# A change to a kernel

A Trainium2 kernel in raw Bass for eight cores. Each change is traced through the code before it is run; then its result is given, and at the end why.

## The inputs

From the reference program:

~~~python
kernel_name = 'mk_conv_seq_d4_conv_nhwc192_r2_8e08f4'
~~~

The reference program's inputs, by name, type and shape, before any split over the cores:

~~~text
x: float32 [16, 56, 56, 96]
L0_conv_norm1_gamma: float32 [96]
L0_conv_norm1_beta: float32 [96]
L0_conv_qkv_w: float32 [96, 288]
L0_conv_qkv_b: float32 [288]
L0_conv_proj_w: float32 [96, 96]
L0_conv_proj_b: float32 [96]
L0_conv_rel_bias_table: float32 [225, 6]
L0_conv_norm2_gamma: float32 [96]
L0_conv_norm2_beta: float32 [96]
L0_conv_mlp_w1: float32 [96, 384]
L0_conv_mlp_b1: float32 [384]
L0_conv_mlp_w2: float32 [384, 96]
L0_conv_mlp_b2: float32 [96]
L1_conv_W1: float32 [32, 96]
L1_conv_b1: float32 [32]
L1_conv_W2: float32 [32, 32]
L1_conv_b2: float32 [32]
L1_conv_mask_token: float32 [8, 32]
L1_conv_Wh: float32 [9216, 32]
L1_conv_bh: float32 [9216]
L1_conv_Wd: float32 [32, 96]
L1_conv_bd: float32 [32]
L1_conv_Wu: float32 [96, 32]
L1_conv_bu: float32 [96]
L2_conv_W1: float32 [32, 96]
L2_conv_b1: float32 [32]
L2_conv_W2: float32 [32, 32]
L2_conv_b2: float32 [32]
L2_conv_mask_token: float32 [8, 32]
L2_conv_Wh: float32 [9216, 32]
L2_conv_bh: float32 [9216]
L2_conv_Wd: float32 [32, 96]
L2_conv_bd: float32 [32]
L2_conv_Wu: float32 [96, 32]
L2_conv_bu: float32 [96]
L3_conv_norm1_g: float32 [96]
L3_conv_norm1_b: float32 [96]
L3_conv_qkv_w: float32 [96, 288]
L3_conv_qkv_b: float32 [288]
L3_conv_rpb_table: float32 [169, 6]
L3_conv_proj_w: float32 [96, 96]
L3_conv_proj_b: float32 [96]
L3_conv_norm2_g: float32 [96]
L3_conv_norm2_b: float32 [96]
L3_conv_fc1_w: float32 [96, 384]
L3_conv_fc1_b: float32 [384]
L3_conv_fc2_w: float32 [384, 96]
L3_conv_fc2_b: float32 [96]
~~~

## The kernel

This version passes the check below. Parts that the changes do not touch are left out, as marked.

~~~python
from contextlib import ExitStack
import math
import numpy as np
import concourse.bass as bass
import concourse.mybir as mybir
F32 = mybir.dt.float32
ALU = mybir.AluOpType
ACT = mybir.ActivationFunctionType
AX = mybir.AxisListType
CORES = 8
P = 128
C = 96
BATCH, SIDE = 16, 56
IMAGES = BATCH // CORES
HEADS = 6
HEAD_DIM = C // HEADS
HIDDEN = 4 * C
SLOTS = HEADS // 2
TILES = 4
SLOT = 64
LN_EPS = 1e-5
DMA = 16
HALO = 3
# ... lines 24 to 36 stand in the diff
    def tiles(self, j):
        return min(TILES, self.windows - TILES * j)
    def place(self, j, t):
        row, col = divmod(self.order[TILES * j + t], self.across)
        return row * self.window, col * self.window
    def runs(self, j):
        kinds = [self.kind_of_window(self.order[TILES * j + t]) for t in range(self.tiles(j))]
        cuts = [0] + [t for t in range(1, len(kinds)) if kinds[t] != kinds[t - 1]] + [len(kinds)]
        return [(kinds[a], a, b) for a, b in zip(cuts, cuts[1:])]
# ... lines 46 to 52 left out
class Constants:
    def __init__(self, nc, ctx):
        self.ident = ctx.enter_context(nc.sbuf_tensor("ident", [P, P], F32))
        self.ones = ctx.enter_context(nc.sbuf_tensor("ones", [P, 512], F32))
        self.minus_half = ctx.enter_context(nc.sbuf_tensor("minus_half", [P, 2, TILES], F32))
        self.cleared = nc.alloc_semaphore("ident_cleared")
    def make(self, pool):
        pool.memset(self.ident[:, :], 0.0).then_inc(self.cleared, 1)
# ... lines 61 to 65 left out
class SwinWeights:
    def __init__(self, nc, ctx, name, shape, w):
        self.shape, self.w = shape, w
        window, tokens = shape.window, shape.tokens
        def sb(label, dims):
            return ctx.enter_context(nc.sbuf_tensor(f"{name}_{label}", dims, F32))
        def sem(label):
            return nc.alloc_semaphore(f"{name}_{label}")
        self.head_mask = sb("head_mask", [C, 2])
        self.wqkv = sb("wqkv", [P, 3 * C])
        self.wproj = sb("wproj", [P, C])
        self.w1 = sb("w1", [P, HIDDEN])
        self.w2 = sb("w2", [P, HIDDEN // P, C])
        self.b2 = sb("b2", [2 * tokens, C])
        self.gamma = sb("gamma", [C, 2])
        self.beta_row = sb("beta_row", [C, 2, C + 1])
        self.bias_in = sb("bias_in", [C + 1, HIDDEN + 3 * C])
        self.table = sb("table", [window, HEADS, 2 * window - 1, window])
        self.rel_raw = sb("rel_raw", [SLOT, HEADS, SLOT])
        self.unreverse = sb("unreverse", [SLOT, 2, SLOT])
        self.mask = sb("mask", [P, 3, SLOT])
        self.rel = sb("rel", [P, 4, HEADS, SLOT])
        self.loaded, self.table_loaded, self.rel_loaded = sem("loaded"), sem("table_loaded"), sem("rel_loaded")
        self.zeroed, self.cleared, self.unreverse_done = sem("zeroed"), sem("cleared"), sem("unreverse_done")
        self.beta1_done, self.beta2_done, self.rel_ordered = sem("beta1_done"), sem("beta2_done"), sem("rel_ordered")
        self.folded = sem("folded")
        self.qkv_loaded = sem("qkv_loaded")
        self.qkv_parts = [
            (self.wqkv[0:C, :], w["qkv_w"]), (self.beta_row[:, 0, C:C + 1], w["beta1"]),
            (self.bias_in[C:C + 1, HIDDEN:], w["qkv_b"]), (self.gamma[:, 0:1], w["gamma1"]),
        ]
        self.parts = [
            (self.head_mask[:, :], w["head_mask"]), (self.w1[0:C, :], w["w1"]),
            (self.bias_in[C:C + 1, 0:HIDDEN], w["b1"]), (self.beta_row[:, 1, C:C + 1], w["beta2"]),
            (self.mask[:, :, :], w["mask"]), (self.gamma[:, 1:2], w["gamma2"]),
            (self.wproj[0:C, :], w["proj_w"]), (self.w2[:, :, :], w["w2"].rearrange("(j p) c -> p j c", p=P)),
            (self.wproj[C:C + 1, :], w["proj_b"]), (self.b2[:, :], w["b2"].to_broadcast([2 * tokens, C])),
        ]
    def load_table(self, eng):
        window, width = self.shape.window, 2 * self.shape.window - 1
        eng.dma_start(self.table[:, :, :, :].rearrange("x h r b -> x (h r) b"),
                      bass.AP(self.w["table"].tensor, 0, [[1, window], [width, HEADS * width], [1, window]])
                      ).then_inc(self.table_loaded, DMA)
    def load_qkv(self, eng, parts):
        eng.wait_ge(self.zeroed, 2)
        for dst, src in parts:
            eng.dma_start(dst, src).then_inc(self.qkv_loaded, DMA)
    def load(self, eng, parts):
        eng.wait_ge(self.zeroed, 2)
        for dst, src in parts:
            eng.dma_start(dst, src).then_inc(self.loaded, DMA)
    def load_rel(self, eng):
        window = self.shape.window
        eng.wait_ge(self.zeroed, 2)
        eng.wait_ge(self.table_loaded, DMA)
        for y in range(window):
            eng.dma_start(self.rel_raw[y * window:(y + 1) * window, :, 0:self.shape.tokens],
                          self.table[:, :, y:y + window, :].rearrange("x h a b -> x h (a b)")
                          ).then_inc(self.rel_loaded, DMA)
# ... lines 125 to 134 left out
    def fold_beta1(self, pe, bank1):
        pe.wait_ge(self.qkv_loaded, DMA * len(self.qkv_parts))
        pe.matmul(bank1[0:C + 1, 0:3 * C], self.beta_row[:, 0, :], self.wqkv[0:C, :], start=True, stop=True
                  ).then_inc(self.beta1_done, 1)
    def fold_beta2(self, pe, bank2):
        pe.wait_ge(self.loaded, DMA * len(self.parts))
        pe.matmul(bank2[0:C + 1, 0:HIDDEN], self.beta_row[:, 1, :], self.w1[0:C, :], start=True, stop=True
                  ).then_inc(self.beta2_done, 1)
    def order_rel(self, pe, bank):
        pe.wait_ge(self.unreverse_done, 1)
        pe.wait_ge(self.rel_loaded, DMA * self.shape.window)
# ... lines 146 to 148 left out
    def fold1(self, dve, bank1):
        dve.wait_ge(self.qkv_loaded, DMA * len(self.qkv_parts))
        dve.wait_ge(self.beta1_done, 1)
        dve.tensor_tensor(self.wqkv[C:C + 1, :], bank1[C:C + 1, 0:3 * C], self.bias_in[C:C + 1, HIDDEN:], ALU.add)
        dve.tensor_scalar(self.wqkv[0:C, :], self.wqkv[0:C, :], self.gamma[:, 0:1], None, ALU.mult
                          ).then_inc(self.folded, 1)
    def fold2(self, dve, bank2):
        dve.wait_ge(self.loaded, DMA * len(self.parts))
        dve.wait_ge(self.beta2_done, 1)
        dve.tensor_tensor(self.w1[C:C + 1, :], bank2[C:C + 1, 0:HIDDEN], self.bias_in[C:C + 1, 0:HIDDEN], ALU.add)
        dve.tensor_scalar(self.w1[0:C, :], self.w1[0:C, :], self.gamma[:, 1:2], None, ALU.mult
                          ).then_inc(self.folded, 1)
    def add_masks(self, dve, bank):
# ... lines 162 to 164 left out
        for kind in range(1, 4):
            last = dve.tensor_tensor(self.rel[:, kind, :, :], ordered,
                                     self.mask[:, kind - 1:kind, :].to_broadcast([P, HEADS, SLOT]), ALU.add)
        last.then_inc(self.folded, 1)
def fill_halo(pool, image, i, done):
    whole = image[0:C, i]
    pool.tensor_copy(whole[:, 0:SIDE, SIDE:WIDE], whole[:, 0:SIDE, 0:HALO]).then_inc(done, 1)
    pool.wait_ge(done, 2 * i + 1)
    pool.tensor_copy(whole[:, SIDE:WIDE, :], whole[:, 0:HALO, :]).then_inc(done, 1)
class Stage:
    def __init__(self, done, count):
        self.done, self.count = done, count
    def wait_for(self, eng):
        eng.wait_ge(self.done, self.count)
class SwinBuffers:
    def __init__(self, nc, ctx, name, shape, from_image):
        def sb(label, dims):
            return ctx.enter_context(nc.sbuf_tensor(f"{name}_{label}", dims, F32))
        N, TOKENS = shape.tokens, 2 * shape.tokens
        self.x_wide = sb("x_all", [P, shape.windows, C])
        self.x_all = self.x_wide[0:TOKENS]
        self.x_t = [sb(f"x_t{i}", [C, TILES, 2, N]) for i in range(2)] if from_image else None
        self.y = [sb(f"y{i}", [TOKENS, TILES, C]) for i in range(2)]
        self.stats = sb("stats", [TOKENS, 2, TILES, 6])
        self.moments = sb("moments", [TOKENS, 6, 2, TILES])
        self.rstd = sb("rstd", [TOKENS, 2, TILES])
        self.xn1, self.xn2 = (sb(f"xn{i}", [TOKENS, TILES, C]) for i in (1, 2))
        self.xn1_t = sb("xn1_t", [P, TILES, 2, SLOT])
        self.xn2_t, self.att_t = (sb(f"{s}_t", [P, TILES, 2, N]) for s in ("xn2", "att"))
        self.q_t = sb("q_t", [C, TILES, 2, SLOT])
        self.k_t = sb("k_t", [C, 2, TILES, 2, N])
        self.v_pair = [sb(f"v_pair{i}", [P, TILES, 2, SLOTS, 2 * HEAD_DIM + 2]) for i in range(2)]
        self.prob = [sb(f"prob{i}", [P, TILES, 2, SLOT]) for i in range(SLOTS)]
        self.row_max = sb("row_max", [P, SLOTS, TILES * 2])
        self.prob_t = [sb(f"prob_t{i}", [P, TILES, 2, SLOT]) for i in range(SLOTS)]
        self.inv_sum = sb("inv_sum", [P, TILES, HEADS])
        self.att = sb("att", [P, TILES, C])
        self.hid_t = sb("hid_t", [P, HIDDEN // P, TILES, 2, N])
        self.pads_done = nc.alloc_semaphore(f"{name}_pads_done")
# ... lines 204 to 218 left out
def swin_block(nc, block, banks, name, weights, buffers, consts, x_in, image, y_out, later, before):
    shape = weights.shape
    ident, minus_half, ones = consts.ident, consts.minus_half, consts.ones
    wqkv, wproj, w1, w2, b2 = weights.wqkv, weights.wproj, weights.w1, weights.w2, weights.b2
    rel, head_mask = weights.rel, weights.head_mask
    N, QUADS = shape.tokens, shape.quads
    WS = shape.window
    KEYS = 2 * SLOT
    TOKENS = 2 * N
    CHUNKS_OF_HIDDEN = HIDDEN // P
# ... lines 229 to 234 stand in the diff
        return nc.alloc_semaphore(f"{name}_{label}")
    x_all, x_t, y, xn1 = buffers.x_all, buffers.x_t, buffers.y, buffers.xn1
    stats, moments, rstd = buffers.stats, buffers.moments, buffers.rstd
# ... lines 238 to 268 left out
    LOADS = [(0, 1), (1, 5), (5, QUADS)]
# ... lines 270 to 274 left out
        sem(s) for s in ("stats_done", "sums_done", "mean_done", "var_done", "rstd_done"))
# ... lines 276 to 290 left out
    if to_image:
        y_taken, y_placed = sem("y_taken"), sem("y_placed")
    y_stored = [sem(f"y_stored{i}") for i in range(2)] if not to_image else None
    @block.sync
    def _(sp):
        def load_x(n):
            windows = slice(TILES * LOADS[n][0], min(TILES * LOADS[n][1], shape.windows))
            sp.dma_start(x_all[:, windows, :], x_in[:, windows, :]).then_inc(x_loaded[n], DMA)
# ... lines 299 to 307 left out
        if not to_image:
            for j in range(QUADS):
                n = shape.tiles(j)
                sp.wait_ge(y_done, j + 1)
                sp.dma_start(y_out[:, TILES * j:TILES * j + n, :], y[j % 2][:, 0:n, :]
                             ).then_inc(y_stored[j % 2], DMA)
            for i in range(2):
                sp.wait_ge(y_stored[i], DMA * len(range(i, QUADS, 2)))
    @block.tensor
    def _(pe):
        def transpose_quad(out, tiles, rows, n):
            for t in range(n):
                last = pe.transpose(out[0:C, t * rows:(t + 1) * rows], tiles[:, t, :], ident[0:rows, 0:rows])
            return last
        def halves(tokens, t):
            if FULL:
                return [(slice(SLOT * img, SLOT * (img + 1)), tokens[:, t, img, :]) for img in range(2)]
# ... lines 325 to 330 stand in the diff
                last = pe.transpose(x_ps[0:TOKENS, t, :], x_t[j % 2][:, t, :, :].rearrange("c i n -> c (i n)"),
                                    ident[0:C, 0:C])
            last.then_inc(x_taken, 1)
        def take_y(j):
            pe.wait_ge(y_done, j + 1)
            if j < FINAL:
                pe.wait_ge(gelu_done, 3 * (j + 1) + 2)
            else:
                pe.wait_ge(y_placed, j)
            transpose_quad(y_bank, y[j % 2], TOKENS, shape.tiles(j)).then_inc(y_taken, 1)
# ... lines 341 to 347 left out
        def key(j):
# ... lines 349 to 352 left out
            elif not from_image:
                pe.wait_ge(weights.folded, 1)
# ... lines 355 to 382 left out
        def attend(j, s):
# ... lines 384 to 388 left out
            elif s == 2 and j > 2 and to_image:
                pe.wait_ge(y_placed, j - 2)
# ... lines 391 to 404 left out
        def att_transposed(j):
            pe.wait_ge(att_done, j + 1)
            if j == MASKS_AT + 1:
                later.wait_for_masks(pe)
            if from_image:
                pe.wait_ge(x_copied, min(j + 4, QUADS))
# ... lines 411 to 422 left out
        def hidden(j, i):
            n = shape.tiles(j)
            if i == 0:
                pe.wait_ge(xn2_t_copied, j + 1)
                if j == 0 and not from_image:
                    pe.wait_ge(weights.folded, 3)
            elif i == 1:
                if j + 2 <= FINAL:
                    pe.wait_ge(s_added, SLOTS * (j + 2) + 1)
                elif j == FINAL and to_image:
                    pe.wait_ge(y_placed, j - 1)
# ... lines 434 to 451 left out
        def step(k):
            placed, earlier, prev, here, after, further, ahead = (
                0 <= k + n < QUADS for n in (-3, -2, -1, 0, 1, 2, 3))
            if k < 0 and (k > -3 or not from_image):
                keep_warm(2, banks[1])
            if k == -1:
                before.wait_for_all(pe)
            if placed and to_image and k <= QUADS:
                take_y(k - 3)
# ... lines 461 to 470 stand in the diff
                query(k + 1)
            if ahead and from_image:
                take_x(k + 3)
            if k == -3:
                before.finish_up(pe)
            if here:
                attend(k, 1)
                attend(k, 2)
                for s in range(SLOTS):
# ... lines 480 to 485 stand in the diff
                else:
                    weights.order_rel(pe, banks[4])
                    weights.fold_beta2(pe, banks[6])
# ... lines 489 to 498 left out
            if prev:
                hidden(k - 1, 2)
            if here:
# ... lines 502 to 511 stand in the diff
        if not from_image:
            pe.wait_ge(consts.cleared, 2)
            keep_warm(2, banks[1])
            weights.fold_beta1(pe, banks[0])
        swin_steps(shape, step)
    @block.scalar
    def _(act):
# ... lines 519 to 526 left out
        def key_copy(j):
# ... lines 528 to 531 left out
            if j == 0 and not from_image:
                act.wait_ge(weights.loaded, DMA * len(weights.parts))
# ... lines 534 to 561 left out
        def step(k):
            prev, here, after, further = (0 <= k + n < QUADS for n in (-1, 0, 1, 2))
            if after:
# ... lines 565 to 570 stand in the diff
            if prev:
                gelu(k - 1, 1)
            if further:
# ... lines 574 to 579 stand in the diff
                key_copy(k + 2)
            if after:
# ... lines 582 to 591 left out
    def _(pool):
# ... lines 593 to 624 left out
        def add_b2(j):
            pool.wait_ge(xn2_done, j + 1)
            if j == 0 and not from_image:
                pool.wait_ge(weights.loaded, DMA * len(weights.parts))
# ... lines 629 to 631 left out
        def step(k):
            earlier, prev, here, further, ahead = (0 <= k + n < QUADS for n in (-2, -1, 0, 2, 3))
            if earlier:
                add_b2(k - 2)
            if ahead and from_image:
                if k == -3:
                    pool.wait_ge(pads_done, 4)
                    before.wait_for_top(pool)
# ... lines 640 to 651 left out
            if k == 0 and from_image:
                before.wait_for_all(pool)
# ... lines 654 to 657 left out
        if not from_image:
            weights.clear(pool)
            consts.make(pool)
            pool.wait_ge(consts.cleared, 2)
        swin_steps(shape, step)
    @block.vector
    def _(dve):
# ... lines 665 to 710 left out
        def wait_for_x(j):
            if from_image:
                dve.wait_ge(x_copied, j + 1)
            elif j in [first for first, _ in LOADS]:
                dve.wait_ge(x_loaded[[first for first, _ in LOADS].index(j)], DMA)
# ... lines 716 to 726 left out
        def add_bias(j, s):
            dve.wait_ge(s_done, j + 1)
            for kind, a, b in shape.runs(j):
                bias = rel[:, kind, 2 * s:2 * s + 2, 0:N].unsqueeze(1).to_broadcast([P, b - a, 2, N])
# ... lines 731 to 751 left out
        def finish(j):
            n = shape.tiles(j)
            dve.wait_ge(mlp_done, j + 1)
            dve.wait_ge(b2_added, j + 1)
            if j > 1 and not to_image:
                dve.wait_ge(y_stored[j % 2], DMA * (j // 2))
            dve.tensor_tensor(y[j % 2][:, 0:n, :], mlp_ps[0:TOKENS, 0:n, :], tokens_of(j), ALU.add
                              ).then_inc(y_done, 1)
        def place_y(j):
            n = shape.tiles(j)
            dve.wait_ge(y_taken, j + 1)
            for t in range(n):
                row, col = shape.place(j, t)
                window = by_token(y_bank, n)[0:C, t].rearrange("c i (r x) -> c i r x", r=WS)
# ... lines 766 to 769 left out
            last.then_inc(y_placed, 1)
        def step(k):
            placed, earlier, prev, here, after, further, ahead = (
# ... lines 773 to 780 left out
            if k == -2:
                before.finish_adds(dve)
            if from_image and k + 2 in range(EARLY):
                normalise1(k + 2)
            if placed and to_image:
# ... lines 786 to 795 stand in the diff
                attention_out(k)
            if k == -1 and not from_image:
                weights.add_masks(dve, banks[4])
                dve.wait_ge(weights.folded, 2)
            if after:
                add_bias(k + 1, 0)
            if k == -1 and not from_image:
# ... lines 803 to 810 stand in the diff
            buffers.pad_ones(dve)
            norm_stats(-2)
            buffers.pad_zeros(dve)
            buffers.pad_sums(dve)
            weights.fold1(dve, banks[0])
# ... lines 816 to 819 left out
DOWN = 32
MASKS = 8
TAPS = 3
LAYERS = 2
# ... lines 824 to 826 left out
UNIT_ROWS = 7
UNIT = UNIT_ROWS * SIDE
GROUP = P // DOWN
HALVES = 2
# ... lines 831 to 835 left out
BANKS_OF_TURNS = -(-TURNS // TURNS_OF_BANK)
# ... lines 837 to 841 left out
class ConvWeights:
    def __init__(self, nc, ctx, w):
        def sb(label, dims):
            return ctx.enter_context(nc.sbuf_tensor(f"conv_{label}", dims, F32))
        self.w_front = sb("w_front", [C, LAYERS, 2, DOWN])
        self.b_front = sb("b_front", [P, LAYERS, 2])
# ... lines 848 to 851 left out
        self.w_hyper = sb("w_hyper", [OUTPUTS, LAYERS, OUTPUTS, FEATURES])
        self.w_up = sb("w_up", [P, LAYERS, C])
        self.b_up = sb("b_up", [C, LAYERS])
        self.down = [sb(f"down{i}", [OUTPUTS, PADDED, PADDED]) for i in range(IMAGES)]
        self.front = sb("front", [P, IMAGES, HALVES, UNIT_ROWS, PADDED])
# ... lines 857 to 861 left out
        self.unit_columns = sb("unit_columns", [P, GROUP])
        self.w_logits = sb("w_logits", [P, LAYERS, GROUP, MASKS])
        self.loaded, self.hyper_loaded = nc.alloc_semaphore("conv_loaded"), nc.alloc_semaphore("conv_hyper_loaded")
        self.repeated, self.blocks_done = nc.alloc_semaphore("conv_repeated"), nc.alloc_semaphore("conv_blocks_done")
        self.columns_copied = nc.alloc_semaphore("conv_columns_copied")
        self.parts, self.hyper_parts = [], []
# ... lines 868 to 883 left out
    def load(self, eng):
        for dst, src in self.parts:
            eng.dma_start(dst, src).then_inc(self.loaded, DMA)
        for dst, src in self.hyper_parts:
            eng.dma_start(dst, src).then_inc(self.hyper_loaded, DMA)
    def repeat(self, dve, ident):
# ... lines 890 to 896 left out
        dve.wait_ge(self.loaded, DMA * len(self.parts))
        dve.tensor_scalar(self.b2_sum[...], self.b2_sum[...], float(MASKS), None, ALU.mult)
    def blocks_on_pe(self, pe, bank, ident):
        pe.wait_ge(self.repeated, 1)
        pe.wait_ge(self.loaded, DMA * len(self.parts))
        same_mask = self.same_mask[...].rearrange("p b u m -> p (b u m)")
        same_unit = self.same_unit[...].rearrange("p q c m -> p (q c m)")
        unit_rows = self.unit_rows[...].rearrange("p c k -> p (c k)")
        pe.matmul(bank[:, 0:P], same_mask, same_mask, start=True, stop=True)
        pe.matmul(bank[:, P:2 * P], same_unit, unit_rows, start=True, stop=True)
        pe.matmul(bank[:, 2 * P:2 * P + GROUP], unit_rows, ident[0:GROUP, 0:GROUP], start=True, stop=True)
        for n in range(LAYERS):
            first = 2 * P + GROUP + n * MASKS
            last = pe.matmul(bank[:, first:first + MASKS], self.w2_rows[:, n].rearrange("j c k -> j (c k)"),
                             self.tokens[:, n, :], start=True, stop=True)
        last.then_inc(self.blocks_done, 1)
    def blocks_on_dve(self, dve, bank):
        dve.wait_ge(self.blocks_done, 1)
        dve.tensor_copy(self.unit_columns[:, :], bank[:, 2 * P:2 * P + GROUP]).then_inc(self.columns_copied, 1)
        dve.tensor_copy(self.mask_sums[:, :], bank[:, 0:P])
        dve.tensor_copy(self.unit_blocks[:, :], bank[:, P:2 * P])
        dve.wait_ge(self.columns_copied, 1)
        first = 2 * P + GROUP
        dve.tensor_tensor(
# ... lines 921 to 930 stand in the diff
        self.conv.clear_borders(pool, image)
    def load(self, sp):
        self.conv.load(sp)
        self.last.load_table(sp)
        self.last.load_qkv(sp, self.last.qkv_parts)
        self.last.load(sp, self.last.parts)
        self.last.load_rel(sp)
    def repeat(self, dve):
        self.conv.repeat(dve, self.consts.ident)
    def order_rel(self, pe, bank):
        self.last.order_rel(pe, bank)
    def add_masks(self, dve, bank):
        dve.wait_ge(self.last.loaded, DMA * len(self.last.parts))
# ... lines 944 to 957 stand in the diff
    def finish_up(self, pe):
        self.up(pe, LAYERS - 1, *self.final)
    def finish_adds(self, dve):
        self.add_up(dve, LAYERS - 1, *self.final)
    def wait_for_top(self, pool):
        pool.wait_ge(self.up_added, ADDS * (LAYERS - 1) + IMAGES * GROUP)
    def wait_for_all(self, eng):
        eng.wait_ge(self.up_added, ADDS * LAYERS)
class Nothing:
    def clear(self, pool):
        pass
    def clear_borders(self, pool, image):
        pass
    def load(self, sp):
        pass
    def repeat(self, dve):
        pass
    def order_rel(self, pe, bank):
        pass
    def add_masks(self, dve, bank):
# ... lines 978 to 986 stand in the diff
    def finish_adds(self, dve):
        pass
    def wait_for_top(self, pool):
# ... lines 990 to 1005 stand in the diff
        used[0] += size
        return spare[:, used[0] - size:used[0]]
    wh_t = borrow(TURNS, OUTPUTS).rearrange("p (i o) -> p i o", o=OUTPUTS)
# ... lines 1009 to 1015 stand in the diff
    minus_top = sb("minus_top", [P, 1])
    row_sum = sb("row_sum", [P, 1])
# ... lines 1018 to 1031 stand in the diff
    exp_done = sem("exp_done")
    weight_spread, pooled_done, features_done, mwf_done = (
        sem(s) for s in ("weight_spread", "pooled_done", "features_done", "mwf_done"))
    wh_turned, wh_copied = sem("wh_turned"), sem("wh_copied")
    mwf_cleared, hyper_done = sem("mwf_cleared"), sem("hyper_done")
# ... lines 1037 to 1044 stand in the diff
        return [(b, g) for b in range(IMAGES) for g in range(HALVES)]
    def use_of(n, b, g):
        return IMAGES * HALVES * n + order(n).index((b, g))
    def up(pe, n, b, g):
        use = use_of(n, b, g)
        pe.wait_ge(mid_done, use + 1)
        for c in range(GROUP):
            if use > 0:
                pe.wait_ge(up_added, GROUP * (use - 1) + c + 1)
            pe.matmul(unit_ps[c][0:C, 0:UNIT], w_up[group(c), n, :], mid[group(c), b, g, :],
                      start=True, stop=True).then_inc(up_done, 1)
    def add_up(dve, n, b, g):
        use = use_of(n, b, g)
        for c in range(GROUP):
            dve.wait_ge(up_done, GROUP * use + c + 1)
            first = UNIT_ROWS * (GROUP * g + c)
            rows = image[0:C, b, first:first + UNIT_ROWS, 0:SIDE]
            dve.scalar_tensor_tensor(rows, unit_ps[c][0:C, 0:UNIT].rearrange("c (r x) -> c r x", r=UNIT_ROWS),
                                     b_up[:, n:n + 1], rows, ALU.add, ALU.add).then_inc(up_added, 1)
    def turns(j):
        return range(TURNS_OF_BANK * j, min(TURNS_OF_BANK * (j + 1), TURNS))
    def group(c):
        return slice(c * DOWN, (c + 1) * DOWN)
# ... lines 1068 to 1074 stand in the diff
                    start = (UNIT_ROWS * (c + GROUP * 0) + TAPS - 1 - g) * PADDED
                    sp.dma_start(flat[group(g), start:start + UNIT_ROWS * PADDED],
                                 front[group(c), b, 0, :, :].rearrange("p y x -> p (y x)")
                                 ).then_inc(down_loaded[b], DMA)
        for n in range(LAYERS):
            for b in range(IMAGES):
# ... lines 1081 to 1104 stand in the diff
                                     weights.w_logits[:, n].rearrange("p c m -> p (c m)"), relu[:, b, h, :],
                                     start=True, stop=True)
            last.then_inc(softmax_pe, 1)
        def turn_max(n):
            pe.wait_ge(softmax_dve, steps_to(SOFTMAX_DVE, "row_max", n))
            pe.wait_ge(front_done, IMAGES * HALVES * (n + 1))
            pe.transpose(max_t_ps, row_max[:, :], ident[:, :]).then_inc(softmax_pe, 1)
# ... lines 1112 to 1115 left out
        def add_sums(n):
            pe.wait_ge(exp_done, n + 1)
            pe.matmul(sum_ps, weights.mask_sums[:, :], row_sum[:, :], start=True, stop=True).then_inc(softmax_pe, 1)
# ... lines 1119 to 1130 left out
        def turn_hyper(n, j):
            use = BANKS_OF_TURNS * n + j
            if use == 0:
                pe.wait_ge(weights.hyper_loaded, DMA * LAYERS)
            if j > 1:
                pe.wait_ge(wh_copied, use - 1)
# ... lines 1137 to 1158 left out
        def convolve(n, b, g):
            use = use_of(n, b, g)
            if b == g == 0:
                pe.wait_ge(w_conv_done, n + 1)
            if g == 0:
                pe.wait_ge(down_loaded[b], DMA * SHIFTS * (n + 1))
                pe.wait_ge(lower_loaded[b], DMA * SHIFTS * (n + 1))
            if use > 1:
                pe.wait_ge(mid_done, use - 1)
            for k in range(TAPS):
                for c in range(GROUP):
                    first = UNIT_ROWS * (GROUP * g + c) + 1
# ... lines 1171 to 1174 left out
        def layer(n):
# ... lines 1176 to 1179 left out
            add_sums(n)
            turn_hyper(n, 2)
            spread_weight(n)
# ... lines 1183 to 1188 stand in the diff
            convolve(n, *first)
            convolve(n, *second)
            up(pe, n, *first)
            convolve(n, *third)
            up(pe, n, *second)
# ... lines 1194 to 1228 stand in the diff
                           accum_out=row_sum[:, :]).then_inc(exp_done, 1)
        def copy_hyper(n, j):
            act.wait_ge(wh_turned, BANKS_OF_TURNS * n + j + 1)
# ... lines 1232 to 1240 left out
                           ).then_inc(hyper_copied[1], 1)
        def convolved(n, b, g):
            use = use_of(n, b, g)
# ... lines 1244 to 1252 stand in the diff
            copy_filters(n)
            for b, g in order(n):
                convolved(n, b, g)
# ... lines 1256 to 1262 stand in the diff
                    start = (UNIT_ROWS * (c + GROUP * 1) + TAPS - 1 - g) * PADDED
                    pool.dma_start(flat[group(g), start:start + UNIT_ROWS * PADDED],
                                 front[group(c), b, 1, :, :].rearrange("p y x -> p (y x)")
                                 ).then_inc(lower_loaded[b], DMA)
        for n in range(LAYERS):
# ... lines 1268 to 1273 left out
    def _(dve):
        def statistics(n):
            dve.wait_ge(softmax_pe, steps_to(SOFTMAX_PE, "logits", n))
            dve.tensor_reduce(row_max[:, :], logit_ps[:, 0:UNIT], AX.X, ALU.max).then_inc(softmax_dve, 1)
# ... lines 1278 to 1298 left out
        def weights_of(n):
# ... lines 1300 to 1311 left out
            for i in range(HALVES):
                outputs = slice(i * JS * GROUP * GROUP, (i + 1) * JS * GROUP * GROUP)
                turned = unit_ps[HALVES + i][0:OUTPUTS, 0:JS * P].rearrange("p (a s) -> p a s", s=DOWN)
                bias = w_hyper[:, n, outputs, DOWN].rearrange("p (a c) -> p a c", c=GROUP)
                for b in range(IMAGES):
                    last = dve.tensor_tensor(w_conv[:, b, outputs].rearrange("p (a c) -> p a c", c=GROUP),
                                             turned[:, :, b * GROUP:(b + 1) * GROUP], bias, ALU.add)
            last.then_inc(w_conv_done, 1)
        dve.memset(mwf[:, :], 0.0).then_inc(mwf_cleared, 1)
        for n in range(LAYERS):
# ... lines 1322 to 1333 stand in the diff
        consts = Constants(nc, ctx)
        first = SwinWeights(nc, ctx, "first", SWINS[0], swin_weights[0])
# ... lines 1336 to 1348 stand in the diff
    x = np.roll(x, (-shape.shift, -shape.shift), axis=(1, 2))
    x = x.reshape(IMAGES, across, n, across, n, C).transpose(0, 2, 4, 1, 3, 5)
    return x.reshape(IMAGES * shape.tokens, shape.windows, C)[:, shape.order]
def from_windows(y, shape):
    n, across = shape.window, shape.across
    y = y[:, np.argsort(shape.order)].reshape(IMAGES, n, n, across, across, C).transpose(0, 3, 1, 4, 2, 5)
    return np.roll(y.reshape(IMAGES, SIDE, SIDE, C), (shape.shift, shape.shift), axis=(1, 2))
def swin_constants(shape):
    n, across, tokens = shape.window, shape.across, shape.tokens
    region = np.zeros((SIDE, SIDE), np.float32)
    parts = (slice(0, -n), slice(-n, -shape.shift), slice(-shape.shift, None))
# ... lines 1360 to 1364 left out
    for kind, window in enumerate((across - 1, (across - 1) * across, shape.windows - 1)):
# ... lines 1366 to 1370 left out
def swin_arrays(shape, gamma1, beta1, qkv_w, qkv_b, proj_w, proj_b, table, gamma2, beta2, w1, b1, w2, b2):
    heads = [*range(0, HEADS, 2), *range(1, HEADS, 2)]
    order = [*range(2 * C)] + [2 * C + h * HEAD_DIM + d for h in heads for d in range(HEAD_DIM)]
# ... lines 1374 to 1402 left out
    for layer, shape in SWINS.items():
# ... lines 1404 to 1412 left out
    last = SWINS[3]
# ... lines 1414 to 1419 left out
~~~

## The check

Each version is built for the chip and then run in the instruction-level simulator with its race detector on. The run must end, and the outputs must be finite and agree with the reference within bounds. A version can fail by a data race, a semaphore race, a deadlock, NaN or inf, wrong values, a read of memory that it has not written, or a refusal by the build. The simulator fills memory that was never written with NaN and refuses most reads of bytes that still belong to an earlier tile.

## Change 1, to the kernel above

~~~diff
--- before.py
+++ after.py
@@ -24,13 +24,16 @@
 WIDE = SIDE + HALO
 WARM = 256
 class SwinShape:
-    def __init__(self, window, shift):
+    def __init__(self, window, shift, inner_first=None):
         self.window, self.shift = window, shift
         self.tokens = window * window
         self.across = SIDE // window
         self.windows = self.across ** 2
         self.quads = -(-self.windows // TILES)
-        self.order = sorted(range(self.windows), key=self.kind_of_window)
+        by_kind = sorted(range(self.windows), key=self.kind_of_window)
+        inner = [w for w in by_kind if self.kind_of_window(w) == 0]
+        edge = [w for w in by_kind if self.kind_of_window(w) > 0]
+        self.order = inner[:inner_first] + edge + inner[len(inner[:inner_first]):]
     def kind_of_window(self, window):
         row, col = divmod(window, self.across)
         return int(col == self.across - 1) + 2 * int(row == self.across - 1)
@@ -229,6 +232,7 @@
     FINAL = QUADS - 1
     MASKS_AT = 8
     EARLY = 2
+    UPPER_PLACED = 9
     FULL = N == SLOT
     from_image, to_image = x_in is None, y_out is None
     def sem(label):
@@ -325,6 +329,8 @@
             return [(slice(0, TOKENS), tokens[:, t, :, :].rearrange("p i n -> p (i n)"))]
         def take_x(j):
             pe.wait_ge(x_cut, j + 1)
+            if j == 0:
+                pe.wait_ge(weights.folded, 3)
             if 0 < j < 4:
                 pe.wait_ge(x_copied, j)
             for t in range(shape.tiles(j)):
@@ -461,10 +467,17 @@
             if after:
                 key(k + 1)
                 value(k + 1)
+            if k == QUADS + 1 and to_image:
+                take_y(k - 3)
+                later.front_on_pe(pe, banks[4], 0)
             if earlier:
                 mlp_out(k - 2)
-            if placed and to_image and k > QUADS:
+            if k == QUADS + 1 and to_image:
+                later.relu_on_pe(pe, banks[6], 1)
+            if k == QUADS + 2 and to_image:
                 take_y(k - 3)
+                later.front_on_pe(pe, banks[1], 1)
+                later.blocks_on_pe(pe, banks[0])
             if here:
                 attend(k, 0)
             if after:
@@ -480,6 +493,9 @@
                     weigh(k, s)
             if prev:
                 xn2_transposed(k - 1)
+            if k == QUADS and to_image:
+                pe.wait_ge(y_placed, UPPER_PLACED)
+                later.relu_on_pe(pe, banks[6], 0)
             if k == -1:
                 if from_image:
                     pe.matmul(o_bank[:, :], ones[:, 0:P], ones[:, :], start=True, stop=True)
@@ -502,10 +518,6 @@
                 project(k)
             if k == MASKS_AT:
                 later.order_rel(pe, banks[6])
-            if k == QUADS:
-                later.fold_on_pe(pe, [banks[2], banks[3], banks[4]])
-            if k > QUADS and to_image:
-                keep_warm(2, banks[1])
         def keep_warm(n, free):
             for _ in range(n):
                 pe.matmul(free[:, 0:WARM], ones[:, 0:P], ones[:, 0:WARM], start=True, stop=True)
@@ -565,6 +577,9 @@
                 query_copy(k + 1)
             if prev:
                 xn2_t_copy(k - 1)
+            if k == QUADS:
+                later.relu_on_act(act, banks[6], 0)
+            if prev:
                 gelu(k - 1, 0)
             if here:
                 att_t_copy(k)
@@ -574,6 +589,10 @@
                 xn1_t_copy(k + 2)
             if prev:
                 gelu(k - 1, 2)
+            if k == QUADS:
+                later.front_on_act(act, banks[4], 0)
+                later.relu_on_act(act, banks[6], 1)
+                later.front_on_act(act, banks[1], 1)
             if after:
                 exp(k + 1, 0)
             if further:
@@ -786,10 +805,12 @@
                 place_y(k - 3)
             if after:
                 v_copy(k + 1)
-            if earlier:
+            if earlier and k < QUADS:
                 finish(k - 2)
             if prev:
                 normalise2(k - 1)
+            if earlier and k >= QUADS:
+                finish(k - 2)
             if ahead and from_image:
                 copy_x(k + 3)
             if here:
@@ -803,8 +824,8 @@
                 weights.fold2(dve, banks[6])
             if k == MASKS_AT:
                 later.add_masks(dve, banks[6])
-            if k == QUADS:
-                later.fold_on_dve(dve, [banks[2], banks[3], banks[4]])
+            if k == QUADS + 2:
+                later.blocks_on_dve(dve, banks[0])
             if k == QUADS - 2:
                 later.repeat(dve)
         if not from_image:
@@ -921,10 +942,52 @@
             self.w_logits[...],
             bank[:, first:first + LAYERS * MASKS].rearrange("p (n m) -> p n m", n=LAYERS).unsqueeze(2)
             .to_broadcast([P, LAYERS, GROUP, MASKS]),
-            self.unit_columns[:, :].unsqueeze(1).unsqueeze(3).to_broadcast([P, LAYERS, GROUP, MASKS]), ALU.mult)
+            self.unit_columns[:, :].unsqueeze(1).unsqueeze(3).to_broadcast([P, LAYERS, GROUP, MASKS]), ALU.mult
+            ).then_inc(self.columns_copied, 1)
+class Features:
+    def __init__(self, nc, ctx, image, weights):
+        def sem(label):
+            return nc.alloc_semaphore(f"conv_{label}")
+        self.image, self.weights = image, weights
+        self.relu = ctx.enter_context(nc.sbuf_tensor("conv_relu", [P, IMAGES, HALVES, UNIT], F32))
+        self.relu_in, self.relu_done = sem("relu_in"), sem("relu_done")
+        self.front_in, self.front_done = sem("front_in"), sem("front_done")
+    def order(self, n):
+        if n == 0:
+            return [(b, h) for h in range(HALVES) for b in range(IMAGES)]
+        return [(b, h) for b in range(IMAGES) for h in range(HALVES)]
+    def use_of(self, n, b, h):
+        return IMAGES * HALVES * n + self.order(n).index((b, h))
+    def half_on_pe(self, pe, bank, n, b, h, kind):
+        for c in range(GROUP):
+            first = UNIT_ROWS * (GROUP * h + c)
+            last = pe.matmul(bank[c * DOWN:(c + 1) * DOWN, 0:UNIT], self.weights.w_front[:, n, kind, :],
+                             self.image[0:C, b, first:first + UNIT_ROWS, 0:SIDE], start=True, stop=True)
+        return last
+    def relu_on_pe(self, pe, bank, n, b, h):
+        use = self.use_of(n, b, h)
+        if use == 0:
+            pe.wait_ge(self.weights.loaded, DMA * len(self.weights.parts))
+        else:
+            pe.wait_ge(self.relu_done, use)
+        self.half_on_pe(pe, bank, n, b, h, 1).then_inc(self.relu_in, 1)
+    def front_on_pe(self, pe, bank, n, b, h):
+        use = self.use_of(n, b, h)
+        if use > 0:
+            pe.wait_ge(self.front_done, use)
+        self.half_on_pe(pe, bank, n, b, h, 0).then_inc(self.front_in, 1)
+    def relu_on_act(self, act, bank, n, b, h):
+        act.wait_ge(self.relu_in, self.use_of(n, b, h) + 1)
+        act.activation(self.relu[:, b, h, :], bank[:, 0:UNIT], ACT.Relu, bias=self.weights.b_front[:, n, 1:2]
+                       ).then_inc(self.relu_done, 1)
+    def front_on_act(self, act, bank, n, b, h):
+        act.wait_ge(self.front_in, self.use_of(n, b, h) + 1)
+        act.activation(self.weights.front[:, b, h, :, 1:1 + SIDE],
+                       bank[:, 0:UNIT].rearrange("p (y x) -> p y x", y=UNIT_ROWS),
+                       ACT.Gelu_apprx_sigmoid, bias=self.weights.b_front[:, n, 0:1]).then_inc(self.front_done, 1)
 class Later:
-    def __init__(self, conv, last, consts):
-        self.conv, self.last, self.consts = conv, last, consts
+    def __init__(self, conv, last, consts, features):
+        self.conv, self.last, self.consts, self.features = conv, last, consts, features
     def clear(self, pool):
         self.last.clear(pool)
     def clear_borders(self, pool, image):
@@ -944,14 +1007,18 @@
         self.last.add_masks(dve, bank)
     def wait_for_masks(self, pe):
         pe.wait_ge(self.last.folded, 1)
-    def fold_on_pe(self, pe, banks):
-        self.last.fold_beta2(pe, banks[0])
-        self.last.fold_beta1(pe, banks[1])
-        self.conv.blocks_on_pe(pe, banks[2], self.consts.ident)
-    def fold_on_dve(self, dve, banks):
-        self.last.fold2(dve, banks[0])
-        self.last.fold1(dve, banks[1])
-        self.conv.blocks_on_dve(dve, banks[2])
+    def blocks_on_pe(self, pe, bank):
+        self.conv.blocks_on_pe(pe, bank, self.consts.ident)
+    def blocks_on_dve(self, dve, bank):
+        self.conv.blocks_on_dve(dve, bank)
+    def relu_on_pe(self, pe, bank, b):
+        self.features.relu_on_pe(pe, bank, 0, b, 0)
+    def front_on_pe(self, pe, bank, b):
+        self.features.front_on_pe(pe, bank, 0, b, 0)
+    def relu_on_act(self, act, bank, b):
+        self.features.relu_on_act(act, bank, 0, b, 0)
+    def front_on_act(self, act, bank, b):
+        self.features.front_on_act(act, bank, 0, b, 0)
 class ConvTail:
     def __init__(self, up, add_up, up_added, final):
         self.up, self.add_up, self.up_added, self.final = up, add_up, up_added, final
@@ -978,9 +1045,17 @@
         pass
     def wait_for_masks(self, pe):
         pass
-    def fold_on_pe(self, pe, banks):
-        pass
-    def fold_on_dve(self, dve, banks):
+    def blocks_on_pe(self, pe, bank):
+        pass
+    def blocks_on_dve(self, dve, bank):
+        pass
+    def relu_on_pe(self, pe, bank, b):
+        pass
+    def front_on_pe(self, pe, bank, b):
+        pass
+    def relu_on_act(self, act, bank, b):
+        pass
+    def front_on_act(self, act, bank, b):
         pass
     def finish_up(self, pe):
         pass
@@ -990,16 +1065,16 @@
         pass
     def wait_for_all(self, eng):
         pass
-def dyn_conv_pair(nc, block, banks, ctx, image, consts, weights, before, last_buffers):
+def dyn_conv_pair(nc, block, banks, ctx, image, consts, weights, features, last, before, last_buffers):
     ident, ones = consts.ident, consts.ones
-    w_front, b_front, w_hyper, w_up, b_up = (
-        weights.w_front, weights.b_front, weights.w_hyper, weights.w_up, weights.b_up)
+    w_hyper, w_up, b_up = weights.w_hyper, weights.w_up, weights.b_up
     down, front = weights.down, weights.front
     def sb(label, dims):
         return ctx.enter_context(nc.sbuf_tensor(f"conv_{label}", dims, F32))
     def sem(label):
         return nc.alloc_semaphore(f"conv_{label}")
     spare = last_buffers.x_wide[:, :, :].rearrange("p w c -> p (w c)")
+    mid = spare[:, spare.shape[1] - IMAGES * HALVES * UNIT:].rearrange("p (b h u) -> p b h u", b=IMAGES, h=HALVES)
     used = [0]
     def borrow(*dims):
         size = math.prod(dims)
@@ -1009,7 +1084,7 @@
     hyper_t = borrow(HALVES, JS, OUTPUTS).rearrange("p (i j o) -> p i j o", i=HALVES, j=JS)
     weight, share = borrow(UNIT), borrow(P)
     w_conv = borrow(IMAGES, OUTPUTS)[0:OUTPUTS].rearrange("p (b o) -> p b o", b=IMAGES)
-    relu = borrow(IMAGES, HALVES, UNIT).rearrange("p (b h u) -> p b h u", b=IMAGES, h=HALVES)
+    relu, relu_done, front_done = features.relu, features.relu_done, features.front_done
     row_max = sb("row_max", [P, 1])
     top = sb("top", [1, IMAGES, MASKS])
     top_wide = sb("top_wide", [1, IMAGES, UNITS, MASKS])
@@ -1018,14 +1093,11 @@
     inv_sum = sb("inv_sum", [P, 1])
     pooled = sb("pooled", [P, HALVES, IMAGES])
     mwf = sb("mwf", [P, DOWN])
-    mid = sb("mid", [P, IMAGES, HALVES, UNIT])
     conv_ps, unit_ps = banks[0:HALVES], banks[HALVES:HALVES + GROUP]
     relu_ps, front_ps = banks[6], banks[7]
     logit_ps, turned_ps = relu_ps, conv_ps
     max_t_ps = front_ps[0:1, 256:256 + P]
     top_ps, sum_ps, mwf_ps = front_ps[:, 200:201], front_ps[:, 201:202], front_ps[:, 202:202 + IMAGES]
-    relu_in, relu_done = sem("relu_in"), sem("relu_done")
-    front_in, front_done = sem("front_in"), sem("front_done")
     down_loaded = [sem(f"down_loaded{i}") for i in range(IMAGES)]
     lower_loaded = [sem(f"lower_loaded{i}") for i in range(IMAGES)]
     softmax_pe, softmax_dve = sem("softmax_pe"), sem("softmax_dve")
@@ -1037,8 +1109,6 @@
     hyper_copied = [sem(f"hyper_copied{i}") for i in range(HALVES)]
     hyper_turned, w_conv_done = sem("hyper_turned"), sem("w_conv_done")
     conv_done, mid_done, up_done, up_added = sem("conv_done"), sem("mid_done"), sem("up_done"), sem("up_added")
-    def half_of(n, b, h):
-        return (n * IMAGES + b) * HALVES + h
     def order(n):
         if n == LAYERS - 1:
             return [(b, g) for g in range(HALVES) for b in range(IMAGES)]
@@ -1068,7 +1138,7 @@
     @block.sync
     def _(sp):
         def shift_rows(n, b):
-            sp.wait_ge(front_done, half_of(n, b, HALVES - 1) + 1)
+            sp.wait_ge(front_done, features.use_of(n, b, 0) + 1)
             flat = down[b][:, :, :].rearrange("p y x -> p (y x)")
             for g in range(TAPS):
                 for c in range(GROUP):
@@ -1081,24 +1151,15 @@
                 shift_rows(n, b)
     @block.tensor
     def _(pe):
-        def front_half(out, n, b, h, kind):
-            for c in range(GROUP):
-                first = UNIT_ROWS * (GROUP * h + c)
-                last = pe.matmul(out[group(c), 0:UNIT], w_front[:, n, kind, :],
-                                 image[0:C, b, first:first + UNIT_ROWS, 0:SIDE], start=True, stop=True)
-            return last
-        def features(n, b, h):
-            use = half_of(n, b, h)
+        def both(n, b, h):
             if n > 0:
                 pe.wait_ge(up_added, ADDS * (n - 1) + UNITS * b + GROUP * (h + 1))
-            if use > 0:
-                pe.wait_ge(relu_done, use)
-            front_half(relu_ps, n, b, h, 1).then_inc(relu_in, 1)
-            if use > 0:
-                pe.wait_ge(front_done, use)
-            front_half(front_ps, n, b, h, 0).then_inc(front_in, 1)
+            features.relu_on_pe(pe, relu_ps, n, b, h)
+            features.front_on_pe(pe, front_ps, n, b, h)
         def logits(n):
             pe.wait_ge(relu_done, IMAGES * HALVES * (n + 1))
+            if n == 0:
+                pe.wait_ge(weights.columns_copied, 2)
             for b in range(IMAGES):
                 for h in range(HALVES):
                     last = pe.matmul(logit_ps[group(HALVES * b + h), 0:UNIT],
@@ -1183,6 +1244,10 @@
             turn_hyper(n, 3)
             turn_hyper(n, 4)
             pool_features(n)
+            if n == 0:
+                last.fold_beta2(pe, relu_ps)
+            else:
+                last.fold_beta1(pe, relu_ps)
             hyper(n)
             turn_filters(n)
             first, second, third, fourth = order(n)
@@ -1194,35 +1259,30 @@
             convolve(n, *fourth)
             up(pe, n, *third)
             if n + 1 < LAYERS:
-                features(n + 1, 0, 0)
-                features(n + 1, 0, 1)
+                pe.wait_ge(last.folded, 2)
+                both(n + 1, 0, 0)
+                both(n + 1, 0, 1)
                 up(pe, n, *fourth)
-                features(n + 1, 1, 0)
-                features(n + 1, 1, 1)
+                both(n + 1, 1, 0)
+                both(n + 1, 1, 1)
                 logits(n + 1)
         before.wait_for(pe)
         for b in range(IMAGES):
-            for h in range(HALVES):
-                features(0, b, h)
+            features.relu_on_pe(pe, relu_ps, 0, b, 1)
+            features.front_on_pe(pe, front_ps, 0, b, 1)
         logits(0)
         for n in range(LAYERS):
             layer(n)
     @block.scalar
     def _(act):
-        def features(n, b, h):
-            use = half_of(n, b, h)
-            act.wait_ge(relu_in, use + 1)
+        def both(n, b, h):
             if n > 0:
                 act.wait_ge(pooled_done, n)
-            act.activation(relu[:, b, h, :], relu_ps[:, 0:UNIT], ACT.Relu, bias=b_front[:, n, 1:2]
-                           ).then_inc(relu_done, 1)
-            act.wait_ge(front_in, use + 1)
+            features.relu_on_act(act, relu_ps, n, b, h)
             if n > 0:
                 act.wait_ge(down_loaded[b], DMA * SHIFTS * n)
                 act.wait_ge(lower_loaded[b], DMA * SHIFTS * n)
-            act.activation(front[:, b, h, :, 1:1 + SIDE],
-                           front_ps[:, 0:UNIT].rearrange("p (y x) -> p y x", y=UNIT_ROWS),
-                           ACT.Gelu_apprx_sigmoid, bias=b_front[:, n, 0:1]).then_inc(front_done, 1)
+            features.front_on_act(act, front_ps, n, b, h)
         def exp(n):
             act.wait_ge(softmax_dve, steps_to(SOFTMAX_DVE, "minus_top", n))
             act.activation(weight[:, :], logit_ps[:, 0:UNIT], ACT.Exp, bias=minus_top[:, :],
@@ -1244,9 +1304,8 @@
             act.wait_ge(conv_done, use + 1)
             act.activation(mid[:, b, g, :], conv_ps[use % 2][:, 0:UNIT], ACT.Gelu_apprx_sigmoid).then_inc(mid_done, 1)
         for n in range(LAYERS):
-            for b in range(IMAGES):
-                for h in range(HALVES):
-                    features(n, b, h)
+            for b, h in features.order(n)[IMAGES if n == 0 else 0:]:
+                both(n, b, h)
             exp(n)
             for j in range(BANKS_OF_TURNS):
                 copy_hyper(n, j)
@@ -1256,7 +1315,7 @@
     @block.gpsimd
     def _(pool):
         def shift_rows(n, b):
-            pool.wait_ge(front_done, half_of(n, b, HALVES - 1) + 1)
+            pool.wait_ge(front_done, features.use_of(n, b, 1) + 1)
             flat = down[b][:, :, :].rearrange("p y x -> p (y x)")
             for g in range(TAPS):
                 for c in range(GROUP):
@@ -1322,12 +1381,16 @@
             statistics(n)
             pool_pixels(n)
             weights_of(n)
+            if n == 0:
+                last.fold2(dve, relu_ps)
+            else:
+                last.fold1(dve, relu_ps)
             for b, g in order(n)[:-1]:
                 add_up(dve, n, b, g)
             if n + 1 < LAYERS:
                 add_up(dve, n, *order(n)[-1])
     return ConvTail(up, add_up, up_added, order(LAYERS - 1)[-1])
-SWINS = {0: SwinShape(8, 4), 3: SwinShape(7, 3)}
+SWINS = {0: SwinShape(8, 4, 20), 3: SwinShape(7, 3)}
 def network(nc, x, y, swin_weights, conv_weights):
     with ExitStack() as ctx:
         image = ctx.enter_context(nc.sbuf_tensor("image", [P, IMAGES, WIDE, WIDE], F32))
@@ -1336,13 +1399,14 @@
         conv = ConvWeights(nc, ctx, conv_weights)
         last = SwinWeights(nc, ctx, "last", SWINS[3], swin_weights[3])
         banks = [ctx.enter_context(nc.psum_tensor(f"bank{i}", [P, 512], F32)) for i in range(8)]
+        features = Features(nc, ctx, image, conv)
         block = ctx.enter_context(nc.Block())
         with ExitStack() as first_ctx:
             first_buffers = SwinBuffers(nc, first_ctx, "first", first.shape, False)
             first_done = swin_block(nc, block, banks, "first", first, first_buffers, consts, x, image, None,
-                                    Later(conv, last, consts), Nothing())
+                                    Later(conv, last, consts, features), Nothing())
         last_buffers = SwinBuffers(nc, ctx, "last", last.shape, True)
-        tail = dyn_conv_pair(nc, block, banks, ctx, image, consts, conv, first_done, last_buffers)
+        tail = dyn_conv_pair(nc, block, banks, ctx, image, consts, conv, features, last, first_done, last_buffers)
         swin_block(nc, block, banks, "last", last, last_buffers, consts, None, image, y, Nothing(), tail)
 def to_windows(x, shape):
     n, across = shape.window, shape.across
~~~

### Trace

1. The diff, in order.
 - `SwinShape`: new `order`, with 20 inner windows, then the edge windows, then the rest.
 - `UPPER_PLACED = 9`; `take_x(0)` waits `folded` 3.
 - PE tail: `take_y(11)` moves before `mlp_out(12)`. Relu/front matmuls go to banks 6, 4 and 1, and `blocks_on_pe` to bank 0. The old folds in banks 2, 3, 4 and the tail `keep_warm` go.
 - ACT: relu/front evacuations are added at k == QUADS.
 - DVE: `finish(k-2)` follows `normalise2` from k = 13, and `blocks_on_dve` moves to k = 15.
 - `columns_copied` gets a second increment. A `Features` class is new, with its own `relu` buffer. `Later`/`Nothing` are rewired.
 - `dyn_conv_pair`: `mid` moves to the tail of the borrowed `x_wide`, the beta folds go into bank 6, and the shift DMAs get new counts.
 - `SWINS[0]` gets 20; `network` builds `features`.

2. Window order. Shape 0 has window 8, across 7, 49 windows, 13 quads. Edge windows number 6 + 6 + 1 = 13 and inner ones 36. Positions 0..19 are inner rows 0..2 (18) plus row 3 cols 0,1. Positions 20..32 are the edges, and 33..48 the other inner ones. For shape 3, `inner[:None]` is everything and the last slice is empty, so the old order stands. `runs(j)` cuts wherever the kind changes: quad 6 (24..27) gives kind 1 for two tiles, then kind 2 for two; quad 8 gives kind 3, then kind 0. `to_windows` and `place` both index `order`. Consistent.

3. Is the upper image complete at `y_placed` 9? Nine quads cover positions 0..35: all edges, inner rows 0..2, and row 3 cols 0..4. The host rolls by -4, so window row r holds image rows 8r+4 to 8r+11, modulo 56. Rows 0..27 need window rows 0, 1, 2 and 6, all within 36 positions. Half 0 reads `first` = 0, 7, 14, 21, which is rows 0..27. Quads 9..12 hold row 3 col 5 and rows 4, 5, hence image rows 28..51. They are disjoint from the reads, so a later `place_y` does not race. The placing lines 766 to 769 are left out; this rests on the roll and on `fill_halo` expecting unrolled coordinates.

4. Progress over the tail. PE k = 13: `take_y(10)`, `xn2_transposed(12)`, `y_placed` 9 (met by `place_y(8)` at DVE k = 11), relu b0. ACT k = 13: `xn2_t_copy(12)`, relu b0, three gelus, front b0, relu b1, front b1. `hidden(12, 1)` waits `y_placed` 11, from `place_y(10)` at DVE k = 13, ahead of `normalise2(12)`. PE k = 14: `take_y(11)` waits `y_done` 12 (`finish(11)`, DVE k = 13) and `gelu_done` 38. Front b0 follows, then `mlp_out(12)`, whose gelus precede front b0 on ACT. Relu b1 waits `relu_done` 1. PE k = 15: `take_y(12)` waits `y_placed` 12, given by `place_y(11)` before `finish(12)`. Front b1 waits `front_done` 1. Blocks need `repeated`, from DVE k = 11. No cycle.

5. Does moving `finish(11)` behind `normalise2(12)` expose the MLP bank? `xn2_done` 13 no longer implies that `finish(11)` is done. That matters if the xn2 transpose shares the MLP bank. The bank table (238 to 268) is left out, so this cannot be settled. Nothing printed shows sharing.

6. Bank 6 at k = 13. Could `hidden(12, 0)` overwrite it while ACT reads it? `xn2_t_copied` comes before the ACT relu, so a shared bank would race. Printed clues: `order_rel` fills bank 6 at step 8 and `wait_for_masks` guards `att_transposed(9)`. `att_transposed` waits `x_copied`, and `take_x(0)` now waits `folded` 3, after fold1 has read bank 6. All this points to bank 6 being the attention-transpose/x bank. Its last copy (12) precedes `project(12)`, `normalise2(12)` and `xn2_transposed(12)`. Closed on those clues.

7. Banks 4, 1 and 0. The old code wrote bank 4 at the end of step 13 with no wait on the gelus of quad 12, so bank 4 is none of their banks; step 14 is later. The old `keep_warm` wrote bank 1 in steps 14 and 15. Bank 0 is written after `y_done` 13; on DVE only `place_y(12)` may be active, on `y_bank`. Whether that is bank 0 is in unseen lines. Later writers of banks 0 and 1 follow `logits(0)`, which waits `columns_copied` 2 and `relu_done` 4. The Trainium skill's PSUM page flags two engines on one bank × quadrant; nothing printed shows such a pair.

8. Feature counts. `order(0)` is (0,0),(1,0),(0,1),(1,1). PE resumes with uses 2, 3, and ACT takes `features.order(0)[2:]`, the same pair. Layer 1 uses 4..7 are in (b,h) order on both engines. SP waits `front_done` 1, 2, 5, 7 and Pool 3, 4, 6, 8, each matching the half its DMA reads. ACT increments in order, so no wait is met by another increment. The biases are covered by the PE's `loaded` wait before `relu_in` 1.

9. Do the early SP DMAs see cleared borders? `front_done` 1 descends from `take_y(11)`, hence `finish(11)` and `b2_added` 12 on Pool at step 13. The `clear_borders` call sits in left-out lines; a call before that point is ordered.

10. Folds. Layer 0: `fold_beta2` writes bank 6 after `add_sums` waited `exp_done` and the maximum was read. DVE fold2 comes after `weights_of(0)`, giving `folded` 2. PE waits for 2 before reusing bank 6. Layer 1: `fold_beta1`, fold1, `folded` 3, awaited by `take_x(0)`. `logits(1)` has been consumed by then. PE's `up` and `convolve` do not wait on the folds, and fold2 waits only on the weight loads and on matmuls PE has already issued. Where visible, `dyn_conv_pair` reassigns the name `last` only inside nested helpers.

11. `mid` in spare. `x_wide` has 6144 columns and `mid` takes 1568, from 4576. With OUTPUTS 96, JS 3 and TURNS about 24, the borrowed part is 2304 + 576 + 392 + 128 + 192 = 3592, below 4576. The final `up` reads `mid` at k = -3, while copies reach column 4576 (window 47) only at quad 11. First writes come after the first block ends. Could the aliased first buffers still be live? `before.wait_for(pe)` precedes every convolve.

12. Space. In the first phase `relu` adds 6272 B. In the last phase `mid`'s 6272 B leave and `relu`'s enter. The last buffers exceed the first by about 5.5 KiB plus conv extras, so the peak hardly moves. Operands: ACT reads PSUM fp32 and writes SBUF, matmul outputs start at partitions 0/32/64/96, and 392 columns fit a bank.

13. No fault follows from the printed lines. The riskiest new access is the relu matmul in bank 6 reading the image at step 13, closed by `pe.wait_ge(y_placed, UPPER_PLACED)` with 36 windows placed. The unprinted bank table leaves some room for a race. The forecast is a pass.

Verdict before the run: it passes the check (chance of passing: 75 in 100).

### Result

The version passed the check. It also gave the right result on a Trainium2 chip.

## Why change 1 passed

A near version failed with a data race:

~~~text
RaceCondition: Single-core race (core 0)
READ(conv_w_logits) without proper synchronization with prior op WRITE(conv_w_logits) which is DVE instruction #571, but this READ is only synchronized with DVE instructions through #567.
Prior Instruction I-3557 : DVE TensorTensor wait:S[conv_columns_copied]>=1 out=[dt.float32@conv_w_logits_set:[[64, 128], [1, 64]]] in=[dt.float32@bank0_set+260:[[512, 128], [8, 2], [0, 4], [1, 8]], dt.float32@conv_unit_columns_set:[[4, 128], [0, 2], [1, 4], [0, 8]]] op=AluOpType.mult 
[cut]
~~~

From that version to this one:

~~~diff
--- before.py
+++ after.py
@@ -943,5 +943,6 @@
             bank[:, first:first + LAYERS * MASKS].rearrange("p (n m) -> p n m", n=LAYERS).unsqueeze(2)
             .to_broadcast([P, LAYERS, GROUP, MASKS]),
-            self.unit_columns[:, :].unsqueeze(1).unsqueeze(3).to_broadcast([P, LAYERS, GROUP, MASKS]), ALU.mult)
+            self.unit_columns[:, :].unsqueeze(1).unsqueeze(3).to_broadcast([P, LAYERS, GROUP, MASKS]), ALU.mult
+            ).then_inc(self.columns_copied, 1)
 class Features:
     def __init__(self, nc, ctx, image, weights):
@@ -1158,4 +1159,6 @@
         def logits(n):
             pe.wait_ge(relu_done, IMAGES * HALVES * (n + 1))
+            if n == 0:
+                pe.wait_ge(weights.columns_copied, 2)
             for b in range(IMAGES):
                 for h in range(HALVES):
~~~

The place where it could most easily break is `w_logits`. DVE writes it last in `blocks_on_dve`, and the PE reads it in `logits(0)`. The old kernel ran that work at `k == QUADS` (13), ahead of `place_y(11)` and `place_y(12)` at steps 14 and 15. A PE wait on placed quads, likely the one behind `before.wait_for(pe)`, therefore covered it. At `k == QUADS + 2` the product is issued after `place_y(12)`, so no `y_placed` count covers it, and `relu_done` comes from ACT.

In this version the multiply carries `.then_inc(self.columns_copied, 1)` and the PE does `pe.wait_ge(weights.columns_copied, 2)`. Count 1 comes from the `unit_columns` copy. DVE waits for 1 before the multiply, so 2 can only mean that the multiply has finished.

The near version lacks exactly these two lines. Its message names `WRITE(conv_w_logits)` as DVE instruction #571, while the READ is synchronized only through #567. The rule that decides comes from the message and the code: a PE read needs a wait that reaches the completion of the DVE write, and a wait on an earlier DVE instruction does not reach it. The near version on a chip: not run.

The trace in hindsight. No step decided it. Step 7 cites "which waits `columns_copied` 2", but only for later writers of banks 0 and 1. It never asks who orders the `w_logits` write before the PE read in `logits(0)`, the hazard that the near version shows. Step 13 names the bank 6 read of the image instead.

One clause of step 10 is false: it says that `up` does not wait on the folds. From the second `up` of layer 0 on, it waits for `up_added`, which DVE gives in `add_up`, issued behind `fold2`. The step's conclusion stands, because `fold2` itself waits only on the weight loads and on a matmul that the PE has issued before. Recounted: 36 windows at `y_placed` 9, `gelu_done` 38, waits 1, 2, 5, 7 and 3, 4, 6, 8, and `mid` from column 4576.

Steps 3, 5, 6, 7 and 9 rested on left-out lines (placing, bank table, `clear_borders`), and step 11 guessed `TURNS`. The pass settles the doubts on banks 6, 4, 1 and 0, the MLP bank and the borders in the simulator. The chip run gave the right result.

To carry over. When producer work moves later on its engine, past the instruction whose semaphore its consumers waited on, list every buffer it writes and find, for each first read on another engine, a wait that reaches that write's own completion.
